# A change to a kernel

A Trainium2 kernel in raw Bass. Each change is traced through the code before it is run; then its result is given, and at the end why.

## The inputs

From the reference program:

~~~python
kernel_name = 'mk_sandwich_d1_jaxref_r4_d56d23'
~~~

The reference program's inputs, by name, type and shape:

~~~text
L0_attn_x: float32 [4, 1024, 512]
L0_attn_Wq: float32 [512, 512]
L0_attn_Wk: float32 [512, 128]
L0_attn_Wv: float32 [512, 128]
L0_attn_Wo: float32 [512, 512]
L0_ffn_gate_w: float32 [64, 512]
L0_ffn_gate_up_proj: float32 [64, 512, 384]
L0_ffn_down_proj: float32 [64, 192, 512]
L0_ffn_shared_gate_w: float32 [384, 512]
L0_ffn_shared_up_w: float32 [384, 512]
L0_ffn_shared_down_w: float32 [512, 384]
~~~

## The kernel

This version passes the check below. Parts that the changes do not touch are left out, as marked.

~~~python
import numpy as np
import concourse.bass as bass
from concourse import mybir
from contextlib import ExitStack
NB, S, D = 4, 1024, 512
H, KVH, HD = 32, 8, 16
REP = H // KVH
P = 128
TT = S // P
NT = NB * TT
DC = D // P
NROT = H + KVH
NQK = NROT * HD
NQKV = NQK + KVH * HD
E, TOPK, CAP = 64, 6, 128
I, SI = 192, 384
IH = I // 2
SIC = SI // P
ROW = D + E + 1
TOKCOL = D + E
T = NB * S
EPS = 1e-5
NEG = -3.0e38
SROWS = 3 * HD
BROWS = SROWS + 2
ROWT = 64
HALF = 512
QPH = HALF // P
ONE = 2.0 ** 15
LEAST = 2.0 ** -100
SCALE_BITS = float(256 << 23)
UNSCALE = HD ** -0.5 / 16.0
def score_units():
    first, second = [], []
    for half, out in ((0, first), (1, second)):
        for kh in range(half + 1):
            for q in range(QPH * half, QPH * (half + 1)):
                w = min(HALF, (q + 1) * P - HALF * kh)
                if 2 * w <= HALF:
                    out += [(half, q, kh, w, (parity, parity + 2)) for parity in range(2)]
                else:
                    out += [(half, q, kh, w, (h,)) for h in range(REP)]
    return first, second
FIRST, SECOND = score_units()
UNITS = FIRST + SECOND
NU = len(UNITS)
NU0 = len(FIRST)
PUNITS = [(qh, kt, max(0, kt * P - qh * HALF)) for qh in range(2) for kt in range(QPH * (qh + 1))]
NP = len(PUNITS)
HALF1 = QPH
DIAG = [kt * P >= qh * HALF for qh, kt, _ in PUNITS]
NDIAG = sum(DIAG)
SLOTS = 4
AHEAD = 8
BANKS = (0, 1, 7)
LAST_Q = TT - 1
def early_plan():
    plan = []
    for step in range(3, TT + 1):
        if step == TT:
            plan.append((step, ("t0", 0)))
        units = [("u", 0, u) for u in range(NU) if UNITS[u][1] == step - 3]
        if step == TT:
            units = EARLIER[4:] + units
        if step == TT - 1:
            EARLIER.extend(units)
            units = units[:4]
        plan += [(step, item) for item in units]
    return plan
def stream_items():
    items = [("u", 0, u) for q in range(LAST_Q - 1, TT) for u in range(NU) if UNITS[u][1] == q]
    for g in range(KVH):
        follow = [("u", g + 1, u) for u in range(NU)] if g + 1 < KVH else []
        if follow:
            follow.insert(NU0 + 10, ("t0", g + 1))
        follow.insert(min(4, len(follow)) if g else 0, ("t1", g))
        items += follow
    return items
STACK_BANK = [4 + j % 2 for j in range(3 * (TT - 1))] + [6] * 3
EARLIER = []
EARLY = early_plan()
STREAM = stream_items()
BANK_OF, BEFORE, RANK = {}, {}, {}
# ... lines 84 to 94 left out
PER_BATCH = len(RANK)
def plan_attention():
    LAT, DRAIN, ROWS = 0.06, 0.17, 2.1
    FAR = 1e9
# ... lines 99 to 109 left out
    st, ex, pv, scored, red, mask = {}, {}, {}, {}, {}, {}
# ... lines 111 to 115 left out
    def before(key):
        g, i = key[0], key[1]
        return (g, i - 1) if i else (g - 1, NP - 1)
    def act_choices():
        out = []
        for j, at in turned.items():
# ... lines 122 to 134 left out
        for item, at in moved.items():
# ... lines 136 to 138 left out
    def pool_choices():
        out = []
        if maskq and maskq[0] + (1,) in ex:
            out.append((max(now["pool"], ex[maskq[0] + (1,)] + LAT), 0, ("mask",) + maskq[0]))
        if finq:
            g, half = finq[0]
            unit = ("u", g, NU0 - 1 if half == 0 else NU - 1)
            if unit in red:
                out.append((max(now["pool"], red[unit] + LAT), 1, ("fin",) + finq[0]))
        if vq and (vq[0] - 2, NP - 1) in pv:
            out.append((max(now["pool"], pv[vq[0] - 2, NP - 1] + LAT), 2, ("v", vq[0])))
        return out
    def follow():
        while True:
            if redq and redq[0] in scored:
                item = redq.pop(0)
                w, heads = UNITS[item[2]][3:]
                now["dve"] = red[item] = max(now["dve"], scored[item] + LAT) + 0.065 + len(heads) * w / 960
                if item[2] == NU - 1:
                    now["dve"] = red[item] = now["dve"] + 0.3
                continue
            choices = act_choices()
            if choices:
                at, _, what = min(choices)
                act.append(what)
                if what[0] == "exp":
                    expq.pop(0)
                    now["act"] = ex[what[1:]] = at + 0.172 + 2 * (HALF - PUNITS[what[2]][2]) / 1200
                elif what[0] == "raw":
                    rawq.pop(0)
                    now["act"] = copied[what[1:]] = at + 0.6
                elif what[0] == "stack":
                    now["act"] = stacked[what[1]] = at + 1.02
                else:
                    now["act"] = freed[what[1]] = at + 0.27
                    rows[what[1]] = now["act"] + ROWS
                continue
            choices = pool_choices()
            if choices:
                at, _, what = min(choices)
                pool.append(what)
                if what[0] == "mask":
                    maskq.pop(0)
                    now["pool"] = mask[what[1:]] = at + 0.64
                elif what[0] == "fin":
                    finq.pop(0)
                    now["pool"] = at + 0.9
                    most["t1" if what[2] else "t0", what[1]] = now["pool"]
                else:
                    vq.pop(0)
                    now["pool"] = vcopy[what[1]] = at + 0.3
                continue
            return
    def bank_free(item):
        occupant = held[BANK_OF[item]]
        if occupant is None:
            return 0.0
        return (red if occupant[0] == "u" else freed).get(occupant, FAR) + LAT
    def can_score(item):
        if UNITS[item[2]][1] < LAST_Q or item[1] > 0:
            return 0.0
        return stacked.get(2, FAR) + LAT
# ... lines 201 to 234 left out
        at, _, what = min(choices)
# ... lines 236 to 256 left out
                half, q, kh, w, heads = UNITS[items[0][2]]
                now["pe"] = at + len(heads) * (w / 2400 + 0.004 + (0.086 if q // QPH == kh else 0))
            for item in items:
                scored[item] = now["pe"] + DRAIN
                held[BANK_OF[item]] = item
            pe.append(("ring", items))
    follow()
    return pe, act, pool
PE_ORDER, ACT_ORDER, POOL_ORDER = plan_attention()
def program(nc, x, w_qkv, w_o, gate_w, w_gu, w_dn, sh_gu, sh_dn, rope_c, rope_s, out, x1_d, acc_d, acc2_d, disp_d):
    f32, bf16, f16 = mybir.dt.float32, mybir.dt.bfloat16, mybir.dt.float16
    i32, u32 = mybir.dt.int32, mybir.dt.uint32
    ALU, AX, ACT = mybir.AluOpType, mybir.AxisListType.X, mybir.ActivationFunctionType
    ctx = ExitStack()
    with ctx:
        def sb(name, shape, dt, where=ctx):
            return where.enter_context(nc.sbuf_tensor(name, shape, dt))
        def sem(name):
            return ctx.enter_context(nc.semaphore(name))
        id_f = sb("id_f", [P, P], f32)
        minus_half = sb("minus_half", [P, TT], f32)
        id_h = sb("id_h", [P, P], f16)
        ps = ctx.enter_context(nc.psum_tensor("ps", [P, 8, 512], f32))
# ... lines 280 to 298 left out
        before = sb("before", [P, P], bf16, att)
# ... lines 300 to 355 left out
        rsum = sb("rsum", [P, 1], f32, wa)
        pexp = sb("pexp", [P, E], f32, wa)
        cst6 = sb("cst6", [P, 2, 6], f32, wa)
        cmv = sb("cmv", [P, 2, 2], f32, wa)
        cvr = sb("cvr", [P, 2], f32, wa)
        crs = sb("crs", [P, 2], f32, wa)
        wa.close()
        att.close()
        last = ExitStack()
        x1_all = sb("x1_all", [P, NT, D], f32, last)
        ex = ExitStack()
        gu_sb = [sb(f"gu_sb{k}", [P, DC, 2 * I], f32, ex) for k in range(AHEAD)]
        dn_sb = [sb(f"dn_sb{k}", [IH, 2, D], f32, ex) for k in range(AHEAD)]
        gx = [sb(f"gx{k}", [P, ROW], f32, ex) for k in range(AHEAD)]
        gxT = [sb(f"gxT{k}", [P, DC, P], f32, ex) for k in range(2)]
        esg = sb("esg", [P, I], f32, ex)
        eh = [sb(f"eh{k}", [P, I], f32, ex) for k in range(2)]
        ehT = [sb(f"ehT{k}", [IH, 2, P], f32, ex) for k in range(2)]
        eo = [sb(f"eo{k}", [P, D], f32, ex) for k in range(4)]
        etok = [sb(f"etok{k}", [P, 1], i32, ex) for k in range(4)]
        XT = NT // (E // 4)
        ex.close()
        fi = ExitStack()
        FT = 2
        FB = 6
        fy = [sb(f"fy{k}", [P, FT, D], f32, fi) for k in range(FB)]
        fz = [sb(f"fz{k}", [P, FT, D], f32, fi) for k in range(FB)]
        fst = sb("fst", [P, 2, FT, 6], f32, fi)
        fmv = sb("fmv", [P, 2, FT, 2], f32, fi)
        fvr = sb("fvr", [P, 2, FT], f32, fi)
# ... lines 386 to 413 left out
        x2_ready, x2t_done, x2T_copied = sem("x2_ready"), sem("x2t_done"), sem("x2T_copied")
        rt_done, gu_done, nmax_ready, pexp_ready, sgm_ready = (
            sem("rt_done"), sem("gu_done"), sem("nmax_ready"), sem("pexp_ready"), sem("sgm_ready"))
        pick_ready, pos_done, slot_ready = sem("pick_ready"), sem("pos_done"), sem("slot_ready")
        hid_ready, ht_done, hidT_copied = sem("hid_ready"), sem("ht_done"), sem("hidT_copied")
        dn_done, ysh_ready = sem("dn_done"), sem("ysh_ready")
        ysh_out = [sem(f"ysh_out{k}") for k in range(2)]
        rows_sent = sem("rows_sent")
        sent = [sem(f"sent{k}") for k in range(4)]
        ew_in = [sem(f"ew_in{k}") for k in range(AHEAD)]
        gx_in = [sem(f"gx_in{k}") for k in range(AHEAD)]
        gxt_done, gxT_copied = sem("gxt_done"), sem("gxT_copied")
        egu_done, esg_ready, eh_ready = sem("egu_done"), sem("esg_ready"), sem("eh_ready")
        eht_done, ehT_copied, edn_done, eo_ready = sem("eht_done"), sem("ehT_copied"), sem("edn_done"), sem("eo_ready")
        added = [sem(f"added{k}") for k in range(2)]
        x1_back = sem("x1_back")
        f_in = [sem(f"f_in{k}") for k in range(FB)]
        fvar_ready, frs_ready, fn_ready, fo_ready = sem("fvar_ready"), sem("frs_ready"), sem("fn_ready"), sem("fo_ready")
        f_out = [sem(f"f_out{k}") for k in range(FB)]
        block = ctx.enter_context(nc.Block())
        ENGINES, PHASES = 5, 2
        def wait_apart(eng, s, value):
            eng.wait_ge(s, value)
            eng.sem_inc(waits_passed, 1)
        def end_phase(eng, b, phase):
            eng.drain().then_inc(phase_end, 1)
            wait_apart(eng, phase_end, (b * PHASES + phase + 1) * ENGINES)
        def end_late_phase(eng, k):
            eng.drain().then_inc(phase_end, 1)
            eng.wait_ge(phase_end, (NB * PHASES + k + 1) * ENGINES)
        x_t = x.rearrange("(n p) d -> n p d", p=P)
        out_t = out.rearrange("(n p) d -> n p d", p=P)
        x1_t = x1_d.rearrange("(n p) d -> n p d", p=P)
# ... lines 447 to 449 left out
        def _(sp):
            for k in range(2):
                sp.dma_start(xin[k][:], x_t[k]).then_inc(x_in[k], 16)
            sp.dma_start(ropec_sb[:], rope_c.rearrange("(t p) c -> p t c", p=P)).then_inc(weights_in, 16)
            sp.dma_start(ropes_sb[:], rope_s.rearrange("(t p) c -> p t c", p=P)).then_inc(weights_in, 16)
            sp.dma_start(wqkv_sb[:], w_qkv.rearrange("(c p) n -> p c n", p=P)).then_inc(weights_in, 16)
            def load_x(b, t):
                sp.dma_start(xin[t % 2][:], x_t[bass.ds(TT * b + t, 1)].squeeze(0)).then_inc(x_in[t % 2], 16)
            with sp.Fori(0, NB) as b:
                for t in range(2, TT):
                    sp.wait_ge(xn_ready, TT * b + t - 1)
                    load_x(b, t)
                def rows(g, half):
                    gg = KVH * b + g
                    sp.wait_ge(maxT_copied, 2 * gg + half + 1)
                    for part in range(2):
                        for parity in range(2):
                            row = ROWT * parity + SROWS + part
                            sp.dma_start(qT[row:row + 1, half, bass.ds(2 * g, 2), :],
                                         mT[half][16 * part + 8 * parity:16 * part + 8 * parity + 8, :]).then_inc(max_rows[half], 16)
                rows(0, 0)
                blank_rows = disp_d.rearrange("(g e p) c -> g p e c", g=KVH, p=P)
                def clear(g):
                    sp.dma_start(acc2_t[bass.ds(TT * b + g, 1)].squeeze(0), blank[:, 0:D]).then_inc(acc_blank, 16)
                    with sp.If(b < 1):
                        sp.dma_start(blank_rows[bass.ds(g, 1)].squeeze(0),
                                     blank[:].unsqueeze(1).broadcast_to((P, E // KVH, ROW))).then_inc(disp_blank, 16)
# ... lines 477 to 488 left out
                for s in range(TT + 3):
                    if s < TT:
                        if s >= 2:
                            sp.wait_ge(x1_ready, TT * b + s - 1)
                        sp.dma_start(xres[s % 2][:], x_t[bass.ds(TT * b + s, 1)].squeeze(0)).then_inc(xres_in[s % 2], 16)
                    t = s - 1
                    if 0 <= t < TT:
                        sp.wait_ge(x1_ready, TT * b + t + 1)
                        sp.dma_start(x1_t[bass.ds(TT * b + t, 1)].squeeze(0), x1[t % 2][:]).then_inc(x1_out[t % 2], 16)
                    t = s - 3
                    if 0 <= t < TT:
                        sp.wait_ge(ysh_ready, TT * b + t + 1)
                        sp.dma_start(acc_t[bass.ds(TT * b + t, 1)].squeeze(0), ysh[t % 2][:]).then_inc(ysh_out[t % 2], 16)
                end_phase(sp, b, 1)
            for k in range(2):
                sp.wait_ge(x1_out[k], 16 * (TT // 2 * NB + 1))
                sp.wait_ge(ysh_out[k], 16 * (TT // 2 * NB + 1))
            end_late_phase(sp, 0)
            def load_weights(e, k):
                sp.dma_start(gu_sb[k][:], w_gu[bass.ds(e, 1)].squeeze(0)).then_inc(ew_in[k], 16)
                sp.dma_start(dn_sb[k][:], w_dn[bass.ds(e, 1)].squeeze(0)).then_inc(ew_in[k], 16)
            def load_rows(e, k):
                sp.dma_start(gx[k][:], disp_d[bass.ds(CAP * e, CAP)]).then_inc(gx_in[k], 16)
            def load_x1(i):
                sp.dma_start(x1_all[:, bass.ds(XT * i, XT), :],
                             x1_t[bass.ds(XT * i, XT)].rearrange("n p d -> p n d")).then_inc(x1_back, 16)
            for k in range(AHEAD):
                load_rows(k, k)
                load_weights(k, k)
            with sp.Fori(0, E // AHEAD - 1) as i:
                for k in range(AHEAD):
                    sp.wait_ge(eo_ready, AHEAD * i + k + 1)
                    load_rows(AHEAD * i + AHEAD + k, k)
                    load_weights(AHEAD * i + AHEAD + k, k)
                    if k == AHEAD // 2 - 1:
                        load_x1(2 * i)
                load_x1(2 * i + 1)
            for i in range(E // 4 - 2, E // 4):
                load_x1(i)
            sp.wait_ge(x1_back, 16 * E // 4)
            end_late_phase(sp, 1)
            fin = T // (P * FT)
            acc_f = acc_d[0:T].rearrange("(n f p) d -> n p f d", p=P, f=FT)
            acc2_f = acc2_d[0:T].rearrange("(n f p) d -> n p f d", p=P, f=FT)
            out_f = out.rearrange("(n f p) d -> n p f d", p=P, f=FT)
            def load_f(j, k):
                sp.dma_start(fy[k][:], acc_f[j]).then_inc(f_in[k], 16)
                sp.dma_start(fz[k][:], acc2_f[j]).then_inc(f_in[k], 16)
            for j in range(FB):
# ... lines 538 to 547 left out
        def _(pe):
            pe.wait_ge(const_ready, 1)
            pe.wait_ge(wmax_ready, 1)
            pe.transpose(ps[0:2, 7, 0:P], wmax[:], id_f[:]).then_inc(wmaxT_done, 1)
            pe.wait_ge(wtop_ready, 1)
            pe.matmul(ps[:, 7, 0:2], v_ones[0][0:2, 0:4, :].rearrange("p t c -> p (t c)"), wdiag[:],
                      start=True, stop=True).then_inc(wmax_spread, 1)
            pe.wait_ge(scale_ready, 1)
            XTB = 6
            def bank2(k):
                return ps[:, 2 * k:2 * k + 2, :].rearrange("p a n -> p (a n)")
            with pe.Fori(0, NB) as b:
                def x_transpose(t):
                    n = TT * b + t
                    pe.wait_ge(xn_ready, n + 1)
                    if t >= 1:
                        pe.wait_ge(xt_copied, n)
                    for c in range(DC):
                        last = pe.transpose(ps[:, XTB, c * P:(c + 1) * P], xn[t % 2][:, c * P:(c + 1) * P], id_f[:])
                    last.then_inc(xt_done, 1)
                def qkv_chunk(t, c):
                    n = TT * b + t
                    acc = bank2(t % 2)
                    if c == 0:
                        pe.wait_ge(xt_copied, n + 1)
                        if t >= 2:
                            pe.wait_ge(qkv_read, n - 1)
                    pe.matmul(acc[:, 0:512], xT[t % 2][:, c, :], wqkv_sb[:, c, 0:512], start=c == 0, stop=c == DC - 1)
                    last = pe.matmul(acc[:, 512:NQKV], xT[t % 2][:, c, :], wqkv_sb[:, c, 512:NQKV],
                                     start=c == 0, stop=c == DC - 1)
                    if c == DC - 1:
                        last.then_inc(qkv_done, 1)
# ... lines 580 to 595 left out
                def free_bank(item):
                    held = BEFORE[item]
                    if held is None:
                        if BANK_OF[item] < 2:
                            pe.wait_ge(qkv_read, TT * b + TT - 1)
                    elif held[0] == "u":
                        pe.wait_ge(sc_reduced, PER_BATCH * b + RANK[held] + 1)
                    else:
                        pe.wait_ge(maxT_copied, 2 * (KVH * b + held[1]) + (held[0] == "t1") + 1)
# ... lines 605 to 628 left out
                def max_transpose(item, bank):
                    half = int(item[0] == "t1")
                    pe.wait_ge(max_ready, 2 * (KVH * b + item[1]) + half + 1)
                    pe.transpose(psh[bank][0:32, 0:P], mb[half][:], id_h[:]).then_inc(maxT_done, 1)
                def ring(items):
                    for item in items:
                        free_bank(item)
                        if item[0] == "u" and item[1] == 0:
                            pe.wait_ge(stack_copied, 3 * (TT * b + UNITS[item[2]][1] + 1))
                    if items[0][0] == "u":
                        score_units(items)
                    else:
                        max_transpose(items[0], BANK_OF[items[0]])
# ... lines 642 to 788 left out
                            last = pe.matmul(ps[:, 3, :], hidT[:, c, :], shdn_sb[:, c, :], start=c == 0, stop=c == SIC - 1)
                        last.then_inc(dn_done, 1)
                end_phase(pe, b, 1)
            end_late_phase(pe, 0)
            def expert(i, k, skip_first=False, last_one=False):
                e = AHEAD * i + k
                gu = ps[:, 1 + k % 2, 0:2 * I]
                def half_gate_up(c0):
                    for c in range(c0, c0 + 2):
                        last = pe.matmul(gu, gxT[k % 2][:, c, :], gu_sb[k][:, c, :], start=c == 0, stop=c == DC - 1)
                    return last
                if not last_one:
                    pe.wait_ge(gx_in[(k + 1) % AHEAD], 16 * (i + 1 + (k + 1) // AHEAD))
                    pe.wait_ge(gxT_copied, e + 1)
                    for c in range(DC):
                        last = pe.transpose(ps[:, 0, c * P:(c + 1) * P], gx[(k + 1) % AHEAD][:, c * P:(c + 1) * P], id_f[:])
                    last.then_inc(gxt_done, 1)
                else:
                    pe.wait_ge(gxT_copied, e + 1)
                pe.wait_ge(ew_in[k], 32 * (i + 1))
                half_gate_up(0)
                if not skip_first:
                    hidden_transpose(e - 1, (k - 1) % 2)
                half_gate_up(2).then_inc(egu_done, 1)
                if not skip_first:
                    down(e - 1, (k - 1) % AHEAD)
            def hidden_transpose(e, k2):
                pe.wait_ge(eh_ready, e + 1)
                for c in range(2):
                    last = pe.transpose(ps[0:IH, 3, c * P:(c + 1) * P], eh[k2][:, c * IH:(c + 1) * IH], id_f[:])
                last.then_inc(eht_done, 1)
            def down(e, k):
                pe.wait_ge(ehT_copied, e + 1)
                if not (isinstance(e, int) and e < 2):
                    pe.wait_ge(eo_ready, e - 1)
                for c in range(2):
                    last = pe.matmul(ps[:, 4 + k % 2, :], ehT[k % 2][:, c, :], dn_sb[k][:, c, :], start=c == 0, stop=c == 1)
                last.then_inc(edn_done, 1)
            pe.wait_ge(gx_in[0], 16)
            for c in range(DC):
                last = pe.transpose(ps[:, 0, c * P:(c + 1) * P], gx[0][:, c * P:(c + 1) * P], id_f[:])
            last.then_inc(gxt_done, 1)
            expert(0, 0, skip_first=True)
            for k in range(1, AHEAD):
                expert(0, k)
            with pe.Fori(1, E // AHEAD - 1) as i:
                for k in range(AHEAD):
                    expert(i, k)
            for k in range(AHEAD):
                expert(E // AHEAD - 1, k, last_one=k == AHEAD - 1)
            hidden_transpose(E - 1, 1)
            down(E - 1, AHEAD - 1)
            end_late_phase(pe, 1)
        @block.scalar
        def _(act):
            act.wait_ge(const_ready, 1)
            for rows_past in (acc_d, acc2_d):
                act.dma_start(rows_past[T:T + CAP], blank[:, 0:D]).then_inc(acc_blank, 16)
            act.drain().then_inc(pv_copied, 1)
            for k in range(2):
                act.sem_inc(x1_out[k], 16)
# ... lines 850 to 854 left out
            with act.Fori(0, NB) as b:
                def copy_xT(t):
                    act.wait_ge(xt_done, TT * b + t + 1)
                    act.activation(xT[t % 2][:].rearrange("p c j -> p (c j)"), ps[:, 6, :], ACT.Copy).then_inc(xt_copied, 1)
                def copy_stack(t, j):
                    n = TT * b + t
                    act.wait_ge(stack_done, 3 * n + j + 1)
                    src = psh[STACK_BANK[3 * t + j]].rearrange("p (h j) -> p h j", j=P)
                    dst = (qT[:, t // QPH, 8 * j:8 * j + 8, t % QPH * P:(t % QPH + 1) * P] if j < 2 else kT[:, :, t * P:(t + 1) * P])
                    act.activation(dst, src, ACT.Copy).then_inc(stack_copied, 1)
                def highs(t):
                    n = TT * b + t
                    k = t % 2
                    act.wait_ge(rot_ready, n + 1)
                    if t >= 2:
                        act.wait_ge(stack_done, 3 * (n - 1))
                    act.activation(stk_q[k][:, :, 0:3:2, :],
                                   rot[k][:, 0:H, :].unsqueeze(2).broadcast_to((P, H, 2, HD)), ACT.Copy)
                    act.activation(stk_k[k][:].rearrange("p g r k d -> p (g r) (k d)")[:, :, 0:2 * HD],
                                   rot[k][:, H:NROT, :].unsqueeze(2).broadcast_to((P, KVH, 4, HD)),
                                   ACT.Copy).then_inc(high_ready, 1)
                def copy_maxT(item):
                    half = int(item[0] == "t1")
                    act.wait_ge(maxT_done, 2 * (KVH * b + item[1]) + half + 1)
                    act.activation(mT[half][:], psh[BANK_OF[item]][0:32, 0:P], ACT.Copy).then_inc(maxT_copied, 1)
                copy_xT(0)
                for s in range(TT + 1):
# ... lines 882 to 886 left out
                    if s == 4:
                        with act.If(b < 1):
                            act.dma_start(wo_sb[:], w_o.rearrange("(c p) n -> p c n", p=P)).then_inc(late_weights_in, 16)
                            act.dma_start(gw_sb[:], gate_w.rearrange("(c p) n -> p c n", p=P)).then_inc(late_weights_in, 16)
                            act.dma_start(shgu_sb[:], sh_gu.rearrange("(c p) n -> p c n", p=P)).then_inc(late_weights_in, 16)
                            act.dma_start(shdn_sb[:], sh_dn.rearrange("(c p) n -> p c n", p=P)).then_inc(late_weights_in, 16)
# ... lines 893 to 903 left out
                def copy_outputs(g, half):
                    gg = KVH * b + g
                    act.wait_ge(pv_done, NP * gg + (HALF1 if half == 0 else NP))
                    act.activation(raw[:, g, half * HALF:(half + 1) * HALF],
                                   ps[:, 6, :], ACT.Copy).then_inc(pv_copied, 1)
                def exponentials(g, i, pair):
                    gg = KVH * b + g
                    c0 = PUNITS[i][2]
                    act.wait_ge(st_done, 2 * NP * gg + 2 * i + pair + 1)
                    if pair == 0 and NP * g + i >= SLOTS:
                        act.wait_ge(pv_done, NP * gg + i - SLOTS + 1)
                    act.activation(pr[i % SLOTS][:, 2 * pair:2 * pair + 2, 0:HALF - c0],
                                   ps[:, 2 + 2 * pair:4 + 2 * pair, 0:HALF - c0], ACT.Exp,
                                   scale=factor).then_inc(exp_done, 1)
# ... lines 918 to 928 left out
                for s in range(TT + 3):
                    t = s - 1
                    if 0 <= t < TT:
                        act.wait_ge(t1_done, TT * b + t + 1)
                        if t >= 1:
                            act.wait_ge(wo_done, TT * b + t)
                        act.activation(anT[:].rearrange("p c j -> p (c j)"), ps[:, 2, :], ACT.Copy).then_inc(anT_copied, 1)
                    t = s - 2
                    if 0 <= t < TT:
                        act.wait_ge(x2t_done, TT * b + t + 1)
                        if t >= 1:
                            act.wait_ge(gu_done, TT * b + t)
                        act.activation(x2T[:].rearrange("p c j -> p (c j)"), ps[:, 7, :], ACT.Copy).then_inc(x2T_copied, 1)
                    t = s - 3
                    if 0 <= t < TT:
                        act.wait_ge(ht_done, TT * b + t + 1)
                        if t >= 1:
                            act.wait_ge(dn_done, TT * b + t)
                        act.activation(hidT[:].rearrange("p c j -> p (c j)"), ps[:, 2, 0:SI], ACT.Copy).then_inc(hidT_copied, 1)
                    t = s - 2
                    if 0 <= t < TT:
# ... lines 950 to 957 left out
                    if 0 <= t < TT:
                        n = TT * b + t
                        act.wait_ge(dn_done, n + 1)
                        if t >= 2:
                            act.wait_ge(ysh_out[t % 2], 16 * (TT // 2 * b + t // 2 + 1))
                        act.activation(ysh[t % 2][:], ps[:, 3, :], ACT.Copy).then_inc(ysh_ready, 1)
                end_phase(act, b, 1)
            end_late_phase(act, 0)
            def copy_rowsT(e, k):
                act.wait_ge(gxt_done, e + 1)
                act.activation(gxT[k % 2][:].rearrange("p c j -> p (c j)"), ps[:, 0, :], ACT.Copy).then_inc(gxT_copied, 1)
            def expert(e, k, skip_first=False, last_one=False):
                if not last_one:
                    copy_rowsT(e + 1, k + 1)
                if not skip_first:
                    hiddenT(e - 1, k - 1)
                act.wait_ge(egu_done, e + 1)
                if not skip_first:
                    act.wait_ge(eh_ready, e)
                act.activation(esg[:], ps[:, 1 + k % 2, 0:I], ACT.Silu).then_inc(esg_ready, 1)
            def hiddenT(e, k):
                act.wait_ge(eht_done, e + 1)
                act.activation(ehT[k % 2][:].rearrange("p c j -> p (c j)"), ps[0:IH, 3, 0:2 * P], ACT.Copy).then_inc(ehT_copied, 1)
            copy_rowsT(0, 0)
            expert(0, 0, skip_first=True)
            for k in range(1, 4):
                expert(k, k)
            with act.Fori(1, E // 4 - 1) as i:
                for k in range(4):
                    expert(4 * i + k, k)
            for k in range(4):
                expert(E - 4 + k, k, last_one=k == 3)
# ... lines 990 to 992 left out
        def _(dve):
# ... lines 994 to 998 left out
            def stats(b, t):
                n = TT * b + t
                k = t % 2
                dve.wait_ge(x_in[k], 16 * ((TT // 2) * b + t // 2 + 1))
                dve.bn_stats(st6[:, k, :], xin[k][:])
                dve.drain()
                dve.bn_aggr(mv[:, k, :], st6[:, k, :])
                dve.drain()
                dve.tensor_scalar(vr[:, k:k + 1], mv[:, k, 1:2], EPS, None, ALU.add).then_inc(var_ready, 1)
            def normalise(b, t):
                n = TT * b + t
                k = t % 2
                dve.wait_ge(rstd_ready, n + 1)
                if t >= 2:
                    dve.wait_ge(xt_done, n - 1)
                dve.tensor_scalar(xn[k][:], xin[k][:], mv[:, k, 0:1], rstd[:, k:k + 1],
                                  ALU.subtract, ALU.mult).then_inc(xn_ready, 1)
            for t in range(2):
                stats(0, t)
# ... lines 1018 to 1025 left out
            dve.drain()
            dve.tensor_scalar(wdiag[:], id_f[0:2, 0:2], wtop[:], None, ALU.mult).then_inc(wtop_ready, 1)
            dve.wait_ge(wmax_spread, 1)
            dve.tensor_scalar(wpow[:], ps[:, 7, 0:2], LEAST, None, ALU.max)
# ... lines 1030 to 1038 left out
            with dve.Fori(0, NB) as b:
# ... lines 1040 to 1087 left out
                def layer_stats(src, t, j, inc):
                    dve.bn_stats(cst6[:, j, :], src)
                    dve.drain()
                    dve.bn_aggr(cmv[:, j, :], cst6[:, j, :])
                    dve.drain()
                    dve.tensor_scalar(cvr[:, j:j + 1], cmv[:, j, 1:2], EPS, None, ALU.add).then_inc(inc, 1)
                for s in range(TT + 3):
# ... lines 1095 to 1161 left out
                    if 0 <= t < TT:
# ... lines 1163 to 1167 left out
                        dve.tensor_scalar(x2[t % 4][:, 0:D], x1[t % 2][:], cmv[:, 1, 0:1], crs[:, 1:2],
                                          ALU.subtract, ALU.mult).then_inc(x2_ready, 1)
                        dve.tensor_scalar(tok[:], tok[:], float(P), None, ALU.add)
                    t = s - 2
                    if 0 <= t < TT:
# ... lines 1173 to 1175 left out
                        if t >= 1:
                            dve.wait_ge(ht_done, n)
                        dve.tensor_tensor(hid[:], gu[:, SI:2 * SI], sgm[:], ALU.mult).then_inc(hid_ready, 1)
                    if s == TT + 1:
                        with dve.If(b < NB - 1):
                            for t in range(2):
                                stats(b + 1, t)
                                normalise(b + 1, t)
                end_phase(dve, b, 1)
            end_late_phase(dve, 0)
            def gated(e, k):
                dve.wait_ge(esg_ready, e + 1)
                gu = ps[:, 1 + k % 2, :]
                dve.tensor_tensor(eh[k % 2][:], gu[:, I:2 * I], esg[:], ALU.mult).then_inc(eh_ready, 1)
            def scaled(i, k, first=False):
                e = AHEAD * i + k
                dve.wait_ge(edn_done, e + 1)
                if not first:
                    dve.wait_ge(added[k % 2], 16 * (AHEAD // 2 * i + k // 2 - 1))
                dve.tensor_copy(etok[k % 4][:], gx[k][:, TOKCOL:TOKCOL + 1].bitcast(i32))
                dve.tensor_scalar(eo[k % 4][:], ps[:, 4 + k % 2, :], gx[k][:, bass.ds(D + e, 1)], None,
                                  ALU.mult).then_inc(eo_ready, 1)
            gated(0, 0)
            for k in range(1, AHEAD):
                gated(k, k)
                scaled(0, k - 1, first=k - 1 < 4)
            gated(AHEAD, 0)
            scaled(0, AHEAD - 1)
            for k in range(1, AHEAD):
                gated(AHEAD + k, k)
# ... lines 1206 to 1216 left out
            def f_stats(j):
# ... lines 1218 to 1227 left out
                dve.drain()
                dve.tensor_scalar(fvr[:, k, :], fmv[:, k, :, 1], EPS, None, ALU.add).then_inc(fvar_ready, 1)
            f_stats(0)
            for j in range(fin):
# ... lines 1232 to 1240 left out
        def _(pool):
# ... lines 1242 to 1269 left out
            def power(b, t):
                n = TT * b + t
                k = t % 2
                pool.wait_ge(var_ready, n + 1)
                pool.tensor_tensor(rstd[:, k:k + 1], vr[:, k:k + 1], minus_half[:, 0:1], ALU.pow).then_inc(rstd_ready, 1)
            power(0, 0)
            power(0, 1)
            with pool.Fori(0, NB) as b:
                def lows(t):
                    n = TT * b + t
                    k = t % 2
                    pool.wait_ge(high_ready, n + 1)
                    pool.tensor_tensor(stk_q[k][:, :, 1, :], rot[k][:, 0:H, :], stk_q[k][:, :, 0, :], ALU.subtract)
                    pool.tensor_tensor(stk_k[k][:, :, :, 2, :], rot[k][:, H:NROT, :].unsqueeze(2).broadcast_to((P, KVH, 2, HD)),
                                       stk_k[k][:, :, :, 0, :], ALU.subtract).then_inc(low_ready, 1)
# ... lines 1285 to 1305 left out
                def copy_v(g):
                    pool.tensor_copy(v_ones[g % 2][:, :, 0:HD], v_all[:, :, g, :]).then_inc(v_ready, 1)
                def mask(g, i):
                    wait_apart(pool, exp_done, 2 * NP * (KVH * b + g) + 2 * i + 2)
                    tile = pr[i % SLOTS][:, :, 0:P]
                    pool.affine_select(out=tile, in_=tile, compare_op=ALU.is_ge, fill=0.0, base=0,
                                       pattern=[[0, REP], [1, P]], channel_multiplier=-1).then_inc(masked, 1)
# ... lines 1313 to 1325 left out
                for s in range(TT + 3):
# ... lines 1327 to 1347 left out
                    if 0 <= t < TT:
                        n = TT * b + t
                        wait_apart(pool, slot_ready, n + 1)
                        for k in range(TOPK):
                            pool.indirect_dma_start(
                                out=disp_d, out_offset=bass.IndirectOffsetOnAxis(ap=slot_i[:, t % 4, k:k + 1], axis=0),
                                in_=x2[t % 4][:], in_offset=None, bounds_check=E * CAP - 1,
                                oob_is_err=False).then_inc(sent[t % 4], 16)
                    if s == TT + 1:
                        with pool.If(b < NB - 1):
# ... lines 1358 to 1364 left out
            def add_rows(e, k):
                wait_apart(pool, eo_ready, e + 1)
                pool.indirect_dma_start(
                    out=(acc_d, acc2_d)[k % 2], out_offset=bass.IndirectOffsetOnAxis(ap=etok[k][:], axis=0),
                    in_=eo[k][:], in_offset=None, bounds_check=T + CAP - 1, compute_op=ALU.add).then_inc(added[k % 2], 16)
            pool.wait_ge(acc_blank, 16 * (2 + NT))
            for k in range(4):
                if k >= 2:
# ... lines 1373 to 1381 left out
            def f_sum(j):
                k = j % FB
                pool.wait_ge(fn_ready, j + 1)
                pool.tensor_tensor(fz[k][:], fy[k][:], x1_all[:, FT * j:FT * (j + 1), :], ALU.add).then_inc(fo_ready, 1)
            for j in range(T // (P * FT)):
                k = j % 2
                pool.wait_ge(fvar_ready, j + 1)
                pool.tensor_tensor(frs[:, k, :], fvr[:, k, :], minus_half[:, 0:FT], ALU.pow).then_inc(frs_ready, 1)
                if j:
                    f_sum(j - 1)
            f_sum(T // (P * FT) - 1)
def rope_tables():
    half = HD // 2
    inv = (np.float32(1) / np.float32(10000) ** (np.arange(half, dtype=np.float32) / np.float32(half))).astype(np.float32)
    ang = np.outer(np.arange(S, dtype=np.float32), inv)
    c, s = np.cos(ang), np.sin(ang)
    return np.repeat(c, 2, axis=1).astype(np.float32), np.concatenate([-s, s], axis=1).astype(np.float32)
def kernel(**inputs):
    import concourse.bacc as bacc
    from concourse.bass_utils import run_bass_kernel_spmd as run
    a = {k: np.asarray(v) for k, v in inputs.items()}
    c, s = rope_tables()
    arrays = {
        "x": a["L0_attn_x"].reshape(T, D),
        "w_qkv": np.concatenate([a["L0_attn_Wq"], a["L0_attn_Wk"], a["L0_attn_Wv"]], axis=1),
        "w_o": a["L0_attn_Wo"],
        "gate_w": np.ascontiguousarray(a["L0_ffn_gate_w"].T),
        "w_gu": np.ascontiguousarray(a["L0_ffn_gate_up_proj"].reshape(E, DC, P, 2 * I).transpose(0, 2, 1, 3)),
        "w_dn": np.ascontiguousarray(a["L0_ffn_down_proj"].reshape(E, 2, IH, D).transpose(0, 2, 1, 3)),
        "sh_gu": np.ascontiguousarray(np.concatenate([a["L0_ffn_shared_gate_w"], a["L0_ffn_shared_up_w"]], axis=0).T),
        "sh_dn": np.ascontiguousarray(a["L0_ffn_shared_down_w"].T),
        "rope_c": c,
        "rope_s": s,
    }
    f32 = mybir.dt.float32
    nc = bacc.Bacc("TRN2", target_bir_lowering=False, num_devices=1)
    args = [nc.dram_tensor(f"{k}_dram", v.shape, f32, kind="ExternalInput").ap() for k, v in arrays.items()]
    out = nc.dram_tensor("out_dram", (T, D), f32, kind="ExternalOutput").ap()
    x1_d = nc.dram_tensor("x1_scratch", (T, D), f32, kind="Internal").ap()
    acc_d = nc.dram_tensor("acc_scratch", (T + CAP, D), f32, kind="Internal").ap()
    acc2_d = nc.dram_tensor("acc2_scratch", (T + CAP, D), f32, kind="Internal").ap()
    disp_d = nc.dram_tensor("dispatch_scratch", (E * CAP, ROW), f32, kind="Internal").ap()
    program(nc, *args, out, x1_d, acc_d, acc2_d, disp_d)
    r = run(nc, [{f"{k}_dram": v for k, v in arrays.items()}], core_ids=[0])
    return r.results[0]["out_dram"].reshape(NB, S, D)
~~~

## The check

Each version is built for the chip and then run in the instruction-level simulator with its race detector on. The run must end, and the outputs must be finite and agree with the reference within bounds. A version can fail by a data race, a semaphore race, a deadlock, NaN or inf, wrong values, a read of memory that it has not written, or a refusal by the build. The simulator fills memory that was never written with NaN and refuses most reads of bytes that still belong to an earlier tile.

## Change 1, to the kernel above

~~~diff
--- before.py
+++ after.py
@@ -52,6 +52,10 @@
 NDIAG = sum(DIAG)
 SLOTS = 4
 AHEAD = 8
+WSLOTS = 4
+GU = DC * 2 * I
+EW = GU + D + D // 2
+IB = I - P
 BANKS = (0, 1, 7)
 LAST_Q = TT - 1
 def early_plan():
@@ -263,7 +267,7 @@
     follow()
     return pe, act, pool
 PE_ORDER, ACT_ORDER, POOL_ORDER = plan_attention()
-def program(nc, x, w_qkv, w_o, gate_w, w_gu, w_dn, sh_gu, sh_dn, rope_c, rope_s, out, x1_d, acc_d, acc2_d, disp_d):
+def program(nc, x, w_qkv, w_o, gate_w, w_ew, sh_gu, sh_dn, rope_c, rope_s, out, x1_d, acc_d, acc2_d, disp_d):
     f32, bf16, f16 = mybir.dt.float32, mybir.dt.bfloat16, mybir.dt.float16
     i32, u32 = mybir.dt.int32, mybir.dt.uint32
     ALU, AX, ACT = mybir.AluOpType, mybir.AxisListType.X, mybir.ActivationFunctionType
@@ -362,18 +366,16 @@
         wa.close()
         att.close()
         last = ExitStack()
+        ew_sb = [sb(f"ew_sb{k}", [P, EW], f32, last) for k in range(WSLOTS)]
         x1_all = sb("x1_all", [P, NT, D], f32, last)
         ex = ExitStack()
-        gu_sb = [sb(f"gu_sb{k}", [P, DC, 2 * I], f32, ex) for k in range(AHEAD)]
-        dn_sb = [sb(f"dn_sb{k}", [IH, 2, D], f32, ex) for k in range(AHEAD)]
         gx = [sb(f"gx{k}", [P, ROW], f32, ex) for k in range(AHEAD)]
         gxT = [sb(f"gxT{k}", [P, DC, P], f32, ex) for k in range(2)]
         esg = sb("esg", [P, I], f32, ex)
-        eh = [sb(f"eh{k}", [P, I], f32, ex) for k in range(2)]
-        ehT = [sb(f"ehT{k}", [IH, 2, P], f32, ex) for k in range(2)]
+        eh = [sb(f"eh{k}", [P, 2 * P], f32, ex) for k in range(2)]
+        ehT = [sb(f"ehT{k}", [P, 2, P], f32, ex) for k in range(2)]
         eo = [sb(f"eo{k}", [P, D], f32, ex) for k in range(4)]
         etok = [sb(f"etok{k}", [P, 1], i32, ex) for k in range(4)]
-        XT = NT // (E // 4)
         ex.close()
         fi = ExitStack()
         FT = 2
@@ -420,7 +422,7 @@
         ysh_out = [sem(f"ysh_out{k}") for k in range(2)]
         rows_sent = sem("rows_sent")
         sent = [sem(f"sent{k}") for k in range(4)]
-        ew_in = [sem(f"ew_in{k}") for k in range(AHEAD)]
+        ew_in = [sem(f"ew_in{k}") for k in range(WSLOTS)]
         gx_in = [sem(f"gx_in{k}") for k in range(AHEAD)]
         gxt_done, gxT_copied = sem("gxt_done"), sem("gxT_copied")
         egu_done, esg_ready, eh_ready = sem("egu_done"), sem("esg_ready"), sem("eh_ready")
@@ -505,27 +507,28 @@
                 sp.wait_ge(ysh_out[k], 16 * (TT // 2 * NB + 1))
             end_late_phase(sp, 0)
             def load_weights(e, k):
-                sp.dma_start(gu_sb[k][:], w_gu[bass.ds(e, 1)].squeeze(0)).then_inc(ew_in[k], 16)
-                sp.dma_start(dn_sb[k][:], w_dn[bass.ds(e, 1)].squeeze(0)).then_inc(ew_in[k], 16)
+                sp.dma_start(ew_sb[k][:], w_ew[bass.ds(e, 1)].squeeze(0)).then_inc(ew_in[k], 16)
             def load_rows(e, k):
                 sp.dma_start(gx[k][:], disp_d[bass.ds(CAP * e, CAP)]).then_inc(gx_in[k], 16)
-            def load_x1(i):
-                sp.dma_start(x1_all[:, bass.ds(XT * i, XT), :],
-                             x1_t[bass.ds(XT * i, XT)].rearrange("n p d -> p n d")).then_inc(x1_back, 16)
+            def load_x1(n):
+                sp.dma_start(x1_all[:, bass.ds(n, 1), :].squeeze(1), x1_t[bass.ds(n, 1)].squeeze(0)).then_inc(x1_back, 16)
             for k in range(AHEAD):
                 load_rows(k, k)
-                load_weights(k, k)
+                if k < WSLOTS:
+                    load_weights(k, k)
             with sp.Fori(0, E // AHEAD - 1) as i:
                 for k in range(AHEAD):
+                    sp.wait_ge(edn_done, AHEAD * i + k + 1)
+                    load_weights(AHEAD * i + WSLOTS + k, k % WSLOTS)
                     sp.wait_ge(eo_ready, AHEAD * i + k + 1)
                     load_rows(AHEAD * i + AHEAD + k, k)
-                    load_weights(AHEAD * i + AHEAD + k, k)
-                    if k == AHEAD // 2 - 1:
-                        load_x1(2 * i)
-                load_x1(2 * i + 1)
-            for i in range(E // 4 - 2, E // 4):
-                load_x1(i)
-            sp.wait_ge(x1_back, 16 * E // 4)
+                    if k % 2:
+                        load_x1(AHEAD // 2 * i + k // 2)
+            for k in range(WSLOTS):
+                sp.wait_ge(edn_done, E - AHEAD + k + 1)
+                load_weights(E - WSLOTS + k, k)
+                load_x1(NT - AHEAD // 2 + k)
+            sp.wait_ge(x1_back, 16 * NT)
             end_late_phase(sp, 1)
             fin = T // (P * FT)
             acc_f = acc_d[0:T].rearrange("(n f p) d -> n p f d", p=P, f=FT)
@@ -795,7 +798,7 @@
                 gu = ps[:, 1 + k % 2, 0:2 * I]
                 def half_gate_up(c0):
                     for c in range(c0, c0 + 2):
-                        last = pe.matmul(gu, gxT[k % 2][:, c, :], gu_sb[k][:, c, :], start=c == 0, stop=c == DC - 1)
+                        last = pe.matmul(gu, gxT[k % 2][:, c, :], ew_sb[k % WSLOTS][:, c * 2 * I:(c + 1) * 2 * I], start=c == 0, stop=c == DC - 1)
                     return last
                 if not last_one:
                     pe.wait_ge(gx_in[(k + 1) % AHEAD], 16 * (i + 1 + (k + 1) // AHEAD))
@@ -805,24 +808,29 @@
                     last.then_inc(gxt_done, 1)
                 else:
                     pe.wait_ge(gxT_copied, e + 1)
-                pe.wait_ge(ew_in[k], 32 * (i + 1))
+                pe.wait_ge(ew_in[k % WSLOTS], 16 * (AHEAD // WSLOTS * i + k // WSLOTS + 1))
                 half_gate_up(0)
                 if not skip_first:
                     hidden_transpose(e - 1, (k - 1) % 2)
                 half_gate_up(2).then_inc(egu_done, 1)
                 if not skip_first:
-                    down(e - 1, (k - 1) % AHEAD)
+                    down(e - 1, (k - 1) % WSLOTS)
             def hidden_transpose(e, k2):
                 pe.wait_ge(eh_ready, e + 1)
                 for c in range(2):
-                    last = pe.transpose(ps[0:IH, 3, c * P:(c + 1) * P], eh[k2][:, c * IH:(c + 1) * IH], id_f[:])
+                    last = pe.transpose(ps[:, 3, c * P:(c + 1) * P], eh[k2][:, c * P:(c + 1) * P], id_f[:])
                 last.then_inc(eht_done, 1)
             def down(e, k):
                 pe.wait_ge(ehT_copied, e + 1)
                 if not (isinstance(e, int) and e < 2):
                     pe.wait_ge(eo_ready, e - 1)
-                for c in range(2):
-                    last = pe.matmul(ps[:, 4 + k % 2, :], ehT[k % 2][:, c, :], dn_sb[k][:, c, :], start=c == 0, stop=c == 1)
+                bank = 4 + 2 * (k % 2)
+                for r in range(2):
+                    pe.matmul(ps[:, bank + r, 0:D // 2], ehT[k % 2][:, 0, :], ew_sb[k][:, GU + r * D // 2:GU + (r + 1) * D // 2],
+                              start=True, stop=False)
+                for r in range(2):
+                    last = pe.matmul(ps[:, bank + r, 0:D // 2], ehT[k % 2][IB * r:IB * (r + 1), 1, :],
+                                     ew_sb[k][IB * r:IB * (r + 1), GU + D:EW], start=False, stop=True)
                 last.then_inc(edn_done, 1)
             pe.wait_ge(gx_in[0], 16)
             for c in range(DC):
@@ -837,7 +845,7 @@
             for k in range(AHEAD):
                 expert(E // AHEAD - 1, k, last_one=k == AHEAD - 1)
             hidden_transpose(E - 1, 1)
-            down(E - 1, AHEAD - 1)
+            down(E - 1, WSLOTS - 1)
             end_late_phase(pe, 1)
         @block.scalar
         def _(act):
@@ -977,7 +985,7 @@
                 act.activation(esg[:], ps[:, 1 + k % 2, 0:I], ACT.Silu).then_inc(esg_ready, 1)
             def hiddenT(e, k):
                 act.wait_ge(eht_done, e + 1)
-                act.activation(ehT[k % 2][:].rearrange("p c j -> p (c j)"), ps[0:IH, 3, 0:2 * P], ACT.Copy).then_inc(ehT_copied, 1)
+                act.activation(ehT[k % 2][:].rearrange("p c j -> p (c j)"), ps[:, 3, 0:2 * P], ACT.Copy).then_inc(ehT_copied, 1)
             copy_rowsT(0, 0)
             expert(0, 0, skip_first=True)
             for k in range(1, 4):
@@ -1186,14 +1194,16 @@
             def gated(e, k):
                 dve.wait_ge(esg_ready, e + 1)
                 gu = ps[:, 1 + k % 2, :]
-                dve.tensor_tensor(eh[k % 2][:], gu[:, I:2 * I], esg[:], ALU.mult).then_inc(eh_ready, 1)
+                dve.tensor_tensor(eh[k % 2][:, 0:I], gu[:, I:2 * I], esg[:], ALU.mult)
+                dve.tensor_tensor(eh[k % 2][:, I:2 * P], gu[:, I + P:2 * I], esg[:, P:I], ALU.mult).then_inc(eh_ready, 1)
             def scaled(i, k, first=False):
                 e = AHEAD * i + k
                 dve.wait_ge(edn_done, e + 1)
                 if not first:
                     dve.wait_ge(added[k % 2], 16 * (AHEAD // 2 * i + k // 2 - 1))
                 dve.tensor_copy(etok[k % 4][:], gx[k][:, TOKCOL:TOKCOL + 1].bitcast(i32))
-                dve.tensor_scalar(eo[k % 4][:], ps[:, 4 + k % 2, :], gx[k][:, bass.ds(D + e, 1)], None,
+                y = ps[:, 4 + 2 * (k % 2):6 + 2 * (k % 2), 0:D // 2]
+                dve.tensor_scalar(eo[k % 4][:].rearrange("p (r d) -> p r d", r=2), y, gx[k][:, bass.ds(D + e, 1)], None,
                                   ALU.mult).then_inc(eo_ready, 1)
             gated(0, 0)
             for k in range(1, AHEAD):
@@ -1396,6 +1406,11 @@
     ang = np.outer(np.arange(S, dtype=np.float32), inv)
     c, s = np.cos(ang), np.sin(ang)
     return np.repeat(c, 2, axis=1).astype(np.float32), np.concatenate([-s, s], axis=1).astype(np.float32)
+def expert_weights(gate_up, down):
+    first = gate_up.reshape(E, DC, P, 2 * I).transpose(0, 2, 1, 3).reshape(E, P, GU)
+    down = down.reshape(E, I, D)
+    rest = np.concatenate([down[:, P:, 0:D // 2], down[:, P:, D // 2:D]], axis=1)
+    return np.ascontiguousarray(np.concatenate([first, down[:, 0:P], rest], axis=2))
 def kernel(**inputs):
     import concourse.bacc as bacc
     from concourse.bass_utils import run_bass_kernel_spmd as run
@@ -1406,8 +1421,7 @@
         "w_qkv": np.concatenate([a["L0_attn_Wq"], a["L0_attn_Wk"], a["L0_attn_Wv"]], axis=1),
         "w_o": a["L0_attn_Wo"],
         "gate_w": np.ascontiguousarray(a["L0_ffn_gate_w"].T),
-        "w_gu": np.ascontiguousarray(a["L0_ffn_gate_up_proj"].reshape(E, DC, P, 2 * I).transpose(0, 2, 1, 3)),
-        "w_dn": np.ascontiguousarray(a["L0_ffn_down_proj"].reshape(E, 2, IH, D).transpose(0, 2, 1, 3)),
+        "w_ew": expert_weights(a["L0_ffn_gate_up_proj"], a["L0_ffn_down_proj"]),
         "sh_gu": np.ascontiguousarray(np.concatenate([a["L0_ffn_shared_gate_w"], a["L0_ffn_shared_up_w"]], axis=0).T),
         "sh_dn": np.ascontiguousarray(a["L0_ffn_shared_down_w"].T),
         "rope_c": c,
~~~

### Trace

1. The hunks, in order.
- Constants: WSLOTS=4, GU=4·384=1536, EW=1536+512+256=2304, IB=64.
- `program` takes `w_ew` in place of `w_gu` and `w_dn`.
- Allocation: four `ew_sb` [128, 2304] go into `last`, ahead of `x1_all`. `gu_sb`, `dn_sb` and `XT` go. `eh` becomes [128,256] and `ehT` [128,2,128].
- `ew_in`: four semaphores instead of eight.
- SP: one weight DMA per expert, a new `edn_done` wait, `load_x1` by single row tile, total 16·NT.
- PE: the gate/up operand, the `ew_in` count, a full-height transpose into bank 3, and `down` into bank pairs 4,5 or 6,7 with four matmuls.
- ACT: `hiddenT` reads all partitions.
- DVE: `gated` is two multiplies; `scaled` reads two banks.
- Host: `expert_weights`.

2. Space. An `ew_sb` slot is 9216 bytes, so four take 36864. `x1_all` is 32·512·4=65536. Removed are 8·6144+8·4096=81920 bytes; added are 36864 plus 512 for `eh`. The expert stage shrinks. The final stage gains 36864 bytes. With `fy` and `fz` (12·4096=49152) it holds 151552 bytes plus small statistics, below the old expert stage's roughly 182 KB. Space is no obstacle.

3. Host layout. `first[e,p]` holds `c*384 + j` from row c·128+p, matching `ew_sb[...][:, c * 2 * I:(c + 1) * 2 * I]`. `down[:, 0:P]` fills columns 1536..2047. `rest` stacks down rows 128..191 columns 0..255 onto partitions 0..63, and the same rows' columns 256..511 onto partitions 64..127. All three parts have 128 rows, so the concatenation on axis 2 gives 2304 columns. Shapes agree.

4. Does every column of `eh` have a writer? The first multiply writes 0:192. The second writes `eh[:, I:2 * P]` = 192:256 from `gu[:, I + P:2 * I]` = columns 320:384 and `esg[:, P:I]` = 128:192, 64 wide each. So `eh` 128:192 and 192:256 both hold hidden units 128..191. Each instruction has one PSUM input and one SBUF input, which is legal. The two writes are disjoint and neither reads the other, so the missing wait between them is harmless.

5. Does `eh_ready`, carried only by the second multiply, cover the first? The Trainium skill's PSUM page gives VectorE's queue as strict FIFO, and an engine-attached increment fires on completion. The second multiply comes behind the first on that queue. The count stays one per expert, so `act.wait_ge(eh_ready, e)` still protects `esg` for both reads.

6. Buffer reuse of `eh` and the gate banks. `gated(e)` overwrites `eh[e%2]`, last read by `hidden_transpose(e-2)`. It waits `esg_ready` e+1, hence `egu_done` e+1, which PE raises after `hidden_transpose(e-1)`. The gate bank 1+e%2 is rewritten at expert e+2; expert e+1 already waited `eh_ready` e+1 inside `hidden_transpose(e)`. Both reuses are ordered.

7. Transpose and `down`. `eh[:, 128:256]` becomes `ehT[:,1,:]`: partitions 0..63 are units 128..191, and 64..127 the same units again. For r=0, `ehT[0:64,1]` meets `ew_sb[0:64, 2048:2304]` and yields output columns 0..255. For r=1, partitions 64..127 yield columns 256..511. The K=128 matmuls use columns 1536+256r onward. Contraction is 128+64=192 units, each once per output column. The duplicate is never counted twice.

8. Are the accumulation flags sound? Order is start on bank B, start on B+1, add on B, add on B+1. The skill says `first_mm` clears bits only within its own 2 KiB bank, so opening B+1 leaves B's bits set. All 256 columns are set by the K=128 matmul before the K=64 one adds. The groups do not share a bank.

9. Row tiles. The K=64 matmuls start at partitions 0 and 64 on both operands, legal starts, and may run together. The PSUM page forbids two row tiles writing one bank at once; here they write B and B+1. The full-height matmul to B+1 uses the rows that the row-64 tile needs, and matmuls start and complete in program order. The K=64 tile's increment on the last instruction therefore covers all four.

10. Bank pairs. Expert parity equals `(k-1)%4` parity: k=0 gives 3, odd, for e-1 odd. PE writes 6,7 for odd and 4,5 for even; DVE reads `4 + 2 * (k % 2)` likewise. The last call is `down(E-1, 3)` for expert 63, pair 6,7. `down(e)` waits `eo_ready` e-1, meaning `scaled(e-2)` has read that pair. For e=0,1 the pairs are fresh after the phase barrier. Banks 0 to 3 belong to the other steps, so no pair is shared. The DVE view [128,2,256] matches `eo` split in two.

11. Bank 3 and `ehT`. `hidden_transpose(e)` follows `down(e-1)`, which waited `ehT_copied` e, so ACT has finished reading bank 3. ACT's write of `ehT[e%2]` follows `eht_done` e+1, behind `down(e-2)` on PE. ACT's k=-1 chooses `ehT[1]`, as PE's 3 does. The copy covers partitions 0..127, all written by both transposes.

12. Weight ring. Prelude: experts 0..3 into slots 0..3. i=0,k=0: wait `edn_done` 1, load expert 4 into slot 0. i=3,k=5: wait 30, load expert 33 into slot 1, formerly expert 29. i=6,k=7: wait 56, load 59 into slot 3. Tail: waits 57..60, loads 60..63. Expert 33 (i=4,k=1) waits `ew_in[1]` ≥ 16·(8+0+1)=144; expert 33 is that slot's ninth load. Expert 63 waits 16·(14+1+1)=256, its sixteenth load. The next load on a slot needs `edn_done` of its occupant, so two DMAs never fill one count together. The wait also follows both the gate matmuls and `down` of that expert.

13. Can SP stall the ring? Expert m+5's weights sit behind `eo_ready` m+1, which needs `down(m)` and, from m=4, older adds. `down(m)` is issued in expert m+1, whose weights were requested at trip m-3. Rows m+8 are requested after `eo_ready` m+1, long before use. No cycle forms.

14. `load_x1`. In the loop n=4i+k//2 for odd k: 0..27. Tail n=28..31. That is 32 DMAs, and 16·32=512 is the awaited total. `squeeze(1)` leaves [128,512] on both sides. Coverage is complete.

15. Does the new placement overwrite something still being read? `ew_sb` lies at the start of `last`, where `x1_all` was loaded later. Compute engines have drained through `end_late_phase(…, 0)`; SP has waited `x1_out` and `ysh_out`. A printed DMA source that is not visibly awaited there is `blank`, counted by `acc_blank`, which Pool awaits later. Its allocation is in left-out lines, so whether it lies in `att` at all is unseen; no fault can be rested on it.

16. Does the final stage collide with expert buffers? `fy` and `fz` now overlay `gx`, `gxT`, `eh`, `eo` rather than `gu_sb`. SP loads them after `end_late_phase(sp, 1)`, following x1 and the engines' drains. The outstanding reader is an add from `eo`; Pool's tail waits are left out, but `load_f` reads `acc_d` itself and already depends on those adds having landed. The new overlay asks for nothing beyond that.

17. Weighing. No printed line yields a certain fault. The riskiest new access is the refill of an `ew_sb` slot under PE's reads, closed by `sp.wait_ge(edn_done, AHEAD * i + k + 1)`. The residual doubt is the unseen location of `blank`, a possible data race. The forecast is a pass.

Verdict before the run: it passes the check (chance of passing: 84 in 100).

### Result

The version passed the check. It also gave the right result on a Trainium2 chip.

## Why change 1 passed

A near version failed with a data race:

~~~text
PsumBankConflict: PSUM bank conflict (core 0): PE WRITE(ps) and the earlier PE WRITE(ps) both use PSUM bank 4, partitions 0-31, and nothing orders them: the earlier instruction is PE instruction #9178 and engine PE is only synchronized with PE instructions through #9174. PSUM collision: two Tensor Engine matmuls from different row tiles (stationary operands at SBUF partitions 0 and 64, tiling mode 64x128) write the same PSUM bank quadrant (partitions 0-127 and 0-127) without ordering. The PE array runs different row tiles of one tiling mode concurrently; on trn2 this is NRT error 1004 (PSUM_COLLISION) at 4 or more fp32 columns per matmul and silently wrong sums at 1-2 columns.
[cut]
~~~

From that version to this one:

~~~diff
--- before.py
+++ after.py
@@ -825,9 +825,11 @@
                 if not (isinstance(e, int) and e < 2):
                     pe.wait_ge(eo_ready, e - 1)
-                y = ps[:, 4 + k % 2, :]
-                pe.matmul(y, ehT[k % 2][:, 0, :], ew_sb[k][:, GU:GU + D], start=True, stop=False)
+                bank = 4 + 2 * (k % 2)
                 for r in range(2):
-                    last = pe.matmul(y[:, r * D // 2:(r + 1) * D // 2], ehT[k % 2][IB * r:IB * (r + 1), 1, :],
-                                     ew_sb[k][IB * r:IB * (r + 1), GU + D:EW], start=False, stop=r == 1)
+                    pe.matmul(ps[:, bank + r, 0:D // 2], ehT[k % 2][:, 0, :], ew_sb[k][:, GU + r * D // 2:GU + (r + 1) * D // 2],
+                              start=True, stop=False)
+                for r in range(2):
+                    last = pe.matmul(ps[:, bank + r, 0:D // 2], ehT[k % 2][IB * r:IB * (r + 1), 1, :],
+                                     ew_sb[k][IB * r:IB * (r + 1), GU + D:EW], start=False, stop=True)
                 last.then_inc(edn_done, 1)
             pe.wait_ge(gx_in[0], 16)
@@ -1201,5 +1203,6 @@
                     dve.wait_ge(added[k % 2], 16 * (AHEAD // 2 * i + k // 2 - 1))
                 dve.tensor_copy(etok[k % 4][:], gx[k][:, TOKCOL:TOKCOL + 1].bitcast(i32))
-                dve.tensor_scalar(eo[k % 4][:], ps[:, 4 + k % 2, :], gx[k][:, bass.ds(D + e, 1)], None,
+                y = ps[:, 4 + 2 * (k % 2):6 + 2 * (k % 2), 0:D // 2]
+                dve.tensor_scalar(eo[k % 4][:].rearrange("p (r d) -> p r d", r=2), y, gx[k][:, bass.ds(D + e, 1)], None,
                                   ALU.mult).then_inc(eo_ready, 1)
             gated(0, 0)
~~~

The change computes the last 64 hidden units of `down` in two row tiles, one for each half of the output columns: `ehT[k % 2][IB * r:IB * (r + 1), 1, :]` starts at SBUF partition 0 for r=0 and 64 for r=1. The Trainium skill's PSUM page says different row tiles must not write one bank and quadrant at the same time. Its TensorE page lets such tiles run concurrently. Program order with no wait between them is therefore not enough.

What keeps this right is `ps[:, bank + r, 0:D // 2]` with `bank = 4 + 2 * (k % 2)`. The two tiles write banks 4 and 5, or 6 and 7. Each bank is opened by its own K=128 matmul with `start=True`, so the following K=64 matmul adds onto set bits in that bank only. The DVE reads the same pair through `ps[:, 4 + 2 * (k % 2):6 + 2 * (k % 2), 0:D // 2]`.

The near version sent both tiles to `y[:, r * D // 2:(r + 1) * D // 2]` inside the single bank `4 + k % 2`. Its message names exactly that: stationary operands at partitions 0 and 64, mode 64x128, both writing PSUM bank 4 unordered. Disjoint columns did not help, because the rule goes by bank and quadrant. Message and skill page agree on error 1004 at 4 or more fp32 columns.

The trace in hindsight. The forecast was right. Step 9 decided it: it found the two row tiles and closed them with "here they write B and B+1"; steps 8 and 10 settled the flags and the pairing of banks. Recounting gives the same numbers: 36864 and 151552 bytes, 144 and 256 on `ew_in`, 512 on `x1_back`. Step 15 left the place of `blank` open, and step 16 rested on unprinted Pool waits for the last adds. The race detector reported nothing on either, which settles them for the simulator; the printed lines still do not show the place of `blank` or Pool's tail waits. Step 17 named the `ew_sb` refill as riskiest, while the near run shows the row-tile writes were the place that actually broke.

To carry over. When work is split into matmuls whose stationary operands start at different SBUF partitions, check that unordered row tiles of one tiling mode do not write the same PSUM bank and quadrant; disjoint columns of one bank are not enough. Then check that each bank has its own `start=True` matmul and that the reader covers both banks.
